# A change to a kernel

A Trainium2 kernel in raw Bass. Each change is traced through the code before it is run; then its result is given, and at the end why.

## The inputs

From the reference program:

~~~python
kernel_name = 'mk_gnn_preln_d2_gnn_r32_d9e01e'
~~~

The reference program's inputs, by name, type and shape:

~~~text
x: float32 [3125, 64]
src: int32 [103125]
dst: int32 [103125]
edge_attr_16: float32 [103125, 16]
edge_type_8: int32 [103125]
edge_weight1: float32 [103125, 1]
L0_gnn_weight: float32 [8, 64, 64]
L0_gnn_h_bias: float32 [64]
L0_gnn_loop_weight: float32 [64, 64]
L1_gnn_weights: float32 [5, 64, 128]
L1_gnn_biases: float32 [5, 64]
L1_gnn_edge_ws: float32 [5, 128, 16]
L1_gnn_edge_bs: float32 [5, 128]
L1_gnn_atts: float32 [5, 2, 128]
~~~

## The kernel

This version passes the check below. Parts that the changes do not touch are left out, as marked.

~~~python
from contextlib import ExitStack, contextmanager
import concourse.bass as bass
from concourse import mybir
ALU = mybir.AluOpType
ACT = mybir.ActivationFunctionType
AX = mybir.AxisListType.X
F32 = mybir.dt.float32
BF16 = mybir.dt.bfloat16
I32 = mybir.dt.int32
U16 = mybir.dt.uint16
P = 128
N, D = 3125, 64
NB = (N + P - 1) // P
NPAD = NB * P
HALF = P // 2
NFULL = N // P
NREST = N - NFULL * P
E = 103125
R = 8
EF = 16
LAYERS, HEADS = 5, 2
NEG_SLOPE = 0.2
LN_EPS = 1e-5
BIG = 1e30
TE, KE = 125, 11
GE = E // (TE * KE)
BUF3 = 3
assert GE * TE * KE == E and GE % BUF3 == 0
G = 8
NG = 104
NT = NG * G
SL = NT * P
GS = G * P
assert NT >= (E + (P - 1) * NB) // P + 1
TURN = 26
NIT = NG // TURN
assert NIT * TURN == NG
NRB = G
TURNS = 4
W_PAY = EF + 4
UNITS = W_PAY // TURNS
ACC = 100
PER_BANK = 5
BANK = 512
NBANK = NB // PER_BANK
EA1 = EF + 1
LOOP = D + HEADS * EA1
XC = HEADS * D + 2 * HEADS
LB = 8
LH = LB // 2
PER_LAYER = 226
FILL_ROWS = SL // P // 16
SB = (NB + 3) // 4
HB = ((NB + 7) // 8, (NB + 3) // 8)
TC = (NT + P - 1) // P
CHUNKS = [(c, min(P, NT - c * P)) for c in range(TC)]
NODE_BATCHES = [(b, min(4, NB - b)) for b in range(0, NB, 4)]
class Order:
    def __init__(self, eng, sem):
        self.eng, self.sem, self.base, self.n = eng, sem, 0, 0
    def step(self, ins):
        self.n += 1
        ins.then_inc(self.sem, 1)
    def settle(self):
        self.eng.wait_ge(self.sem, self.base + self.n)
    def link(self, ins):
        self.step(ins)
        self.settle()
    @contextmanager
    def loop(self, count, per):
        base, n = self.base, self.n
        with self.eng.Fori(0, count) as i:
            self.base, self.n = base + n + i * per, 0
            yield i
            assert self.n == per, (self.n, per)
        self.base, self.n = base, n + count * per
def build_gnn(nc, x, src, dst, edge_attr_16, edge_type_8, edge_weight1, L0_gnn_weight, L0_gnn_h_bias,
              L0_gnn_loop_weight, L1_gnn_weights, L1_gnn_biases, L1_gnn_edge_ws, L1_gnn_edge_bs, L1_gnn_atts, out):
    def dram(name, shape, dt=F32):
        return nc.dram_tensor(name, shape, dt, kind="Internal").ap()
    rows_dram = dram("rows_dram", [GE, 2, TE * KE], U16)
    slots = dram("slots", [SL, W_PAY])
    fill_dram = dram("fill_dram", [SL + NPAD, 4])
    ea_dram = dram("ea_dram", [P, NT * EF])
# ... lines 85 to 90 left out
    with ExitStack() as ctx:
        def sb(name, shape, dt=F32, where=ctx):
            return where.enter_context(nc.sbuf_tensor(name, shape, dt))
        def sem(name):
            return ctx.enter_context(nc.semaphore(name))
        ps = ctx.enter_context(nc.psum_tensor("ps", [P, 8, BANK], F32))
# ... lines 97 to 119 left out
        with ExitStack() as prep:
# ... lines 121 to 125 left out
            hi_hot = sb("hi_hot", [TE, BUF3, KE, NB], BF16, prep)
            payload = sb("payload", [TE, BUF3, KE * W_PAY], F32, prep)
            snap = sb("snap", [P, BUF3, KE + 1, NB], F32, prep)
            picked = sb("picked", [TE, KE, NB], F32, prep)
# ... lines 130 to 132 left out
            before = sb("before", [P, P], F32, prep)
# ... lines 134 to 136 left out
            first = sb("first", [P, NB], F32, prep)
            spare_row = sb("spare_row", [P, NB], F32, prep)
            before16 = sb("before16", [P, P], BF16, prep)
            ones16 = sb("ones16", [P, 1], BF16, prep)
            zeros16 = sb("zeros16", [P, BANK], BF16, prep)
            empty_slots = sb("empty_slots", [P, 4, W_PAY], F32, prep)
            empty_fill = sb("empty_fill", [P, FILL_ROWS, 4], F32, prep)
            w_types = sb("w_types", [D, R * D], F32, prep)
            w_loop = sb("w_loop", [D, D], F32, prep)
            bias_types = sb("bias_types", [P, D], F32, prep)
            tab0_sb = sb("tab0_sb", [P, R * D], F32, prep)
            hT = sb("hT", [D, NPAD], F32, prep)
            hT_block = sb("hT_block", [D, P], F32, prep)
            centred0 = sb("centred0", [P, NB, D], F32, prep)
            with ExitStack() as stage:
                edge_i = sb("edge_i", [GE, 3, KE * TE], I32, stage)
                edge_t = sb("edge_t", [GE, 6, KE, TE], F32, stage)
                part_i = sb("part_i", [GE, 2, KE * TE], I32, stage)
            with ExitStack() as stage:
                row_in = sb("row_in", [P, BUF3, 2, KE * TE], U16, stage)
                lo_hotT = sb("lo_hotT", [P, BUF3, KE, TE], F32, stage)
                same = sb("same", [TE, BUF3, KE, TE], BF16, stage)
        idx_stage = sb("idx_stage", [P, TURN * G], I32)
        ring = sb("ring", [P, TURN * G * P])
        hT_l = ring[0:D, 0:NPAD]
        sumsT = ring[0:LOOP + 1, NPAD:2 * NPAD]
        ring0 = ring[:, 0:TURN * G * D].rearrange("p (t c) -> p t c", c=D)
        left_over = ring[:, TURN * G * D:]
        back_size = 2 * P * W_PAY
        back = left_over[0:NG, 0:back_size].rearrange("p (q c) -> p q c", q=2)
        rest = left_over[:, back_size:]
        iota_tile, blk = rest[:, 0:NT], rest[:, NT:2 * NT]
        off_f = rest[0:1, 2 * NT:4 * NT].rearrange("p (a t) -> p a t", a=2)
        ea_pack = rest[:, 4 * NT:4 * NT + 2 * NG * EF].rearrange("p (q c) -> p q c", q=2)
        ce_size, onehot_size, sums_size = LAYERS * HEADS * NT, 2 * G * P, 2 * G * D
        ce_sb = left_over[:, 0:ce_size].rearrange("p (c t) -> p c t", t=NT)
        onehot0 = left_over[:, ce_size:ce_size + onehot_size].rearrange("p (q t c) -> p q t c", q=2, t=G)
        sums0 = left_over[:, ce_size + onehot_size:ce_size + onehot_size + sums_size].rearrange(
            "p (q t c) -> p q t c", q=2, t=G)
        centred = left_over[:, ce_size + onehot_size + sums_size:][:, 0:NB * D].rearrange("p (b d) -> p b d", d=D)
        ea_in_sb = sb("ea_in_sb", [P, 2, G * EF])
        keep = sb("keep", [NG, GS], BF16)
        keep_neg = sb("keep_neg", [NG, GS], BF16)
        keep_back_neg = sb("keep_back_neg", [NG, GS], BF16)
        head_run = sb("head_run", [NG, GS], BF16)
        head_neg = sb("head_neg", [NG, GS], BF16)
        tail_neg = sb("tail_neg", [NG, GS], BF16)
        row_flags = sb("row_flags", [P, 3, P])
        carry_row = sb("carry_row", [P, P])
        carry_col = sb("carry_col", [P, P])
        carry_in = sb("carry_in", [P, 4])
        with ExitStack() as zero:
            pay = sb("pay", [P, 4, NT], F32, zero)
            idx0 = sb("idx0", [P, NT + TURN * G], I32, zero)
            src_hi = sb("src_hi", [P, NT], F32, zero)
            w_turned = sb("w_turned", [P, LAYERS, D], F32, zero)
            att = sb("att", [P, LAYERS, 2 * HEADS], F32, zero)
            edge_nat = sb("edge_nat", [P, LAYERS, EF], F32, zero)
            edge_bias = sb("edge_bias", [P, LAYERS], F32, zero)
# ... lines 196 to 234 left out
        sj_picked = picked_n[:, 0:LH * G * HEADS * NB].rearrange("p (q u h b) -> p q u h b", q=LH, u=G, h=HEADS)
        loop_messages = picked_n[:, 0:2 * 4 * HEADS * D].rearrange("p (q b h d) -> p q b h d", q=2, h=HEADS, d=D)
        scores, running, total = scores_all[:], run_total[:, 0], run_total[:, 1]
        consts_ready = sem("consts_ready")
        dve_steps = sem("dve_steps")
        act_steps = sem("act_steps")
        pe_steps = sem("pe_steps")
        pool_steps = sem("pool_steps")
        prep_over = sem("prep_over")
        edges_in = sem("edges_in")
        x_in = sem("x_in")
        rows_out = sem("rows_out")
        edge_rows_ready = sem("edge_rows_ready")
        edge_cols_ready = sem("edge_cols_ready")
        edge_turned = sem("edge_turned")
        edge_turn_used = sem("edge_turn_used")
        hist_onehots = sem("hist_onehots")
        hist_used = sem("hist_used")
        hist_read = sem("hist_read")
        prefix_done = sem("prefix_done")
        scat = [sem(f"scat{q}") for q in range(BUF3)]
        rows_in = [sem(f"rows_in{q}") for q in range(BUF3)]
        pos_onehots = sem("pos_onehots")
        pos_masks = sem("pos_masks")
        counts_ready = sem("counts_ready")
        snap_ready = sem("snap_ready")
        looked_up = sem("looked_up")
        pos_ready = sem("pos_ready")
        back_in = [sem(f"back_in{q}") for q in range(2)]
        ea_out = [sem(f"ea_out{q}") for q in range(2)]
        staged = sem("staged")
        gathered = [sem(f"gathered{j}") for j in range(TURN)]
        sums_ready = sem("sums_ready")
        sums_used = sem("sums_used")
        hT_turned = sem("hT_turned")
        w0_in = sem("w0_in")
        h_ready = sem("h_ready")
        loop_done = sem("loop_done")
        acc_read = sem("acc_read")
        back_packed = sem("back_packed")
        back_turned = sem("back_turned")
        block_ready = sem("block_ready")
        tiles_ready = sem("tiles_ready")
        tiles_iota = sem("tiles_iota")
        proj_done = sem("proj_done")
        tab0_out = sem("tab0_out")
        tab0_staged = sem("tab0_staged")
        var_ready = sem("var_ready")
        std_ready = sem("std_ready")
        w1_in = sem("w1_in")
        w1_zeroed = sem("w1_zeroed")
        w1_turned = sem("w1_turned")
        w1_copied = sem("w1_copied")
        w1_products = sem("w1_products")
        edge_att_ready = sem("edge_att_ready")
        edge_att8_in = sem("edge_att8_in")
        ea_back_turned = sem("ea_back_turned")
# ... lines 292 to 346 left out
        nodes_in = [x[0:NFULL * P].rearrange("(b p) d -> p b d", p=P), x[NFULL * P:N]]
        slots_by_row = slots.rearrange("(g u e) w -> u g (e w)", u=G, e=P)
        tab0_rows = tab0.rearrange("n (r d) -> (n r) d", d=D)
        tab0_blocks = tab0.rearrange("(b p) c -> b p c", p=P)
        ring_rows = ring[:].rearrange("p (t c) -> p t c", c=P)
        def by_tile(line):
            whole = (NT // P) * P * P
            return (line[0:whole].rearrange("(c t e) -> t c e", t=P, e=P),
                    line[whole:SL].rearrange("(t e) -> t e", e=P))
        def bank(b, rows, cols, start=0):
            return ps[0:rows, b, start:start + cols]
        def acc_all(c0, c1):
            return ps[:, 0:NBANK, 0:PER_BANK * ACC].rearrange("p k (b c) -> p k b c", c=ACC)[:, :, :, c0:c1]
        @block.gpsimd
        def _(pool):
# ... lines 362 to 376 left out
            pool.wait_ge(init_out, 32)
            def arrived(semaphore, value):
                pool.wait_ge(semaphore, value)
                order.settle()
                order.step(nc.gpsimd.tensor_tensor(gate[:], gate[:], gate[:], ALU.add))
            with order.loop(GE // BUF3, BUF3) as i:
                for q in range(BUF3):
                    arrived(pos_ready, i * BUF3 + q + 1)
                    for k in range(KE):
                        pool.indirect_dma_start(
                            slots, bass.IndirectOffsetOnAxis(ap=pos[:, q, k:k + 1], axis=0),
                            payload[:, q, k * W_PAY:(k + 1) * W_PAY], None).then_inc(scat[q], 16)
            pool.wait_ge(prep_over, 1)
            nc.gpsimd.iota(iota_tile[:], [[1, G], [G, NG]], base=0, channel_multiplier=0,
                           allow_small_or_imprecise_dtypes=True).then_inc(tiles_iota, 1)
            def gather(table, ring_rows, it):
                for j in range(TURN):
                    arrived(staged, it * TURN + j + 1)
                    for t in range(j * G, (j + 1) * G):
                        pool.indirect_dma_start(
                            ring_rows[:, t, :], None, table,
                            bass.IndirectOffsetOnAxis(ap=idx_stage[:, t:t + 1], axis=0),
                        ).then_inc(gathered[j], 16)
# ... lines 400 to 402 left out
            with order.loop(LAYERS, 2 + NG) as l:
                arrived(fill_ready, l + 1)
                for b in range(NB):
                    pool.indirect_dma_start(
                        fill_dram, bass.IndirectOffsetOnAxis(ap=start_row[:, b:b + 1], axis=0),
                        node_terms[:, b, :], None).then_inc(fill_out, 16)
                arrived(tab1_out, l * 16 + 16)
                with order.loop(NIT, TURN) as i:
                    gather(tab1, ring_rows, (l + 1) * NIT + i)
        @block.sync
        def _(sp):
# ... lines 414 to 422 left out
                         L0_gnn_weight.rearrange("r i o -> i r o")).then_inc(w0_in, 16)
            sp.dma_start(w_loop[:], L0_gnn_loop_weight).then_inc(w0_in, 16)
            sp.dma_start(bias_types[:], L0_gnn_h_bias.partition_broadcast(P)).then_inc(w0_in, 16)
            sp.wait_ge(empty_ready, 1)
            sp.dma_start(slots.rearrange("(p r c) w -> p r (c w)", p=P, c=4),
                         empty_slots[:].rearrange("p c w -> p (c w)").unsqueeze(1)
                         .to_broadcast([P, SL // (4 * P), 4 * W_PAY])).then_inc(init_out, 16)
            sp.dma_start(fill_dram[0:SL].rearrange("(p a r) c -> p a (r c)", p=P, r=FILL_ROWS),
                         empty_fill[:].rearrange("p r c -> p (r c)").unsqueeze(1)
                         .to_broadcast([P, SL // P // FILL_ROWS, FILL_ROWS * 4])).then_inc(init_out, 16)
            sp.wait_ge(edge_rows_ready, 2)
            sp.dma_start(rows_dram.rearrange("g a k -> g (a k)"),
                         rows16[:].rearrange("g a k -> g (a k)")).then_inc(rows_out, 16)
            sp.wait_ge(rows_out, 16)
            sp.wait_ge(edge_turn_used, KE)
            rows_flat = rows_dram.rearrange("g a k -> (g a k)")
            with sp.Fori(0, GE // BUF3) as i:
                for q in range(BUF3):
                    sp.wait_ge(payload_free, i * BUF3 + q + 1)
                    sp.dma_start(row_in[:, q, :, :].rearrange("p a k -> p (a k)"),
                                 rows_flat[bass.ds((i * BUF3 + q) * (2 * KE * TE), 2 * KE * TE)]
                                 .partition_broadcast(P)).then_inc(rows_in[q], 16)
                    sp.dma_start(payload[:, q, :].rearrange("e (k w) -> e k w", w=W_PAY)[:, :, 0:EF],
                                 edge_attr_16.rearrange("(g k e) f -> g e k f", k=KE, e=TE)
                                 [bass.ds(i * BUF3 + q, 1)].rearrange("o e k f -> (o e) k f")
                                 ).then_inc(rows_in[q], 16)
            sp.wait_ge(prep_over, 1)
            sp.wait_ge(tab0_out, 16 * (NB + 1))
            with sp.Fori(0, NRB // 2) as i:
                for q in range(2):
                    sp.wait_ge(back_packed, (i * 2 + q + 1) * UNITS)
                    sp.dma_start(back[:, q, :],
                                 slots_by_row[bass.ds(i * 2 + q, 1)].rearrange("o g c -> (o g) c")).then_inc(back_in[q], 16)
            sp.wait_ge(w1_zeroed, 1)
            sp.dma_start(w_ext[:, :, 0:HEADS * D], L1_gnn_weights.rearrange("l i o -> i l o")).then_inc(w1_in, 16)
            sp.dma_start(edge_nat[:], L1_gnn_edge_ws.rearrange("l c f -> c l f")).then_inc(w1_in, 16)
            sp.dma_start(w_out[LOOP:LOOP + 1, :, :], L1_gnn_biases.unsqueeze(0)).then_inc(w1_in, 16)
            with nc.allow_non_contiguous_dma(reason="small weights, turned"):
                sp.dma_start(edge_bias[:], L1_gnn_edge_bs.rearrange("l c -> c l")).then_inc(w1_in, 16)
                for h in range(HEADS):
                    for side in range(2):
                        sp.dma_start(att[h * D:(h + 1) * D, :, side * HEADS + h],
                                     L1_gnn_atts[:, h, side * D:(side + 1) * D].rearrange("l c -> c l")).then_inc(w1_in, 16)
                    for l in range(LAYERS):
                        sp.dma_start(w_out[D + h * EA1:D + h * EA1 + EF, l, :],
                                     L1_gnn_edge_ws[l, h * D:(h + 1) * D, :].rearrange("c f -> f c")).then_inc(w1_in, 16)
                    sp.dma_start(w_out[D + h * EA1 + EF:D + (h + 1) * EA1, :, :],
                                 L1_gnn_edge_bs[:, h * D:(h + 1) * D].unsqueeze(0)).then_inc(w1_in, 16)
            sp.wait_ge(edge_att_ready, 1)
            for k in range(G):
                sp.dma_start(edge_att8[k * EF:(k + 1) * EF, k, :], edge_att[:]).then_inc(edge_att8_in, 16)
            sp.wait_ge(keys_ready, 1)
            whole, left = by_tile(lo_dram)
            sp.dma_start(whole, lo16[:, 0:NT // P, :]).then_inc(keys_out, 16)
            sp.dma_start(left, lo16[0:NT % P, NT // P, :]).then_inc(keys_out, 16)
            with nc.allow_non_contiguous_dma(reason="the slots beside each row"):
                sp.dma_start(keys[1:NG, 0:1], keys[0:NG - 1, GS:GS + 1]).then_inc(keys_in, 16)
                sp.dma_start(keys[0:NG - 1, GS + 1:GS + 2], keys[1:NG, 1:2]).then_inc(keys_in, 16)
            def load_features(turns, i, j):
                sp.wait_ge(ea_used, turns * TURN + j + 1)
                sp.dma_start(ea_in_sb[:, j % 2, :],
                             ea_dram[:, bass.ds(i * (TURN * G * EF) + j * G * EF, G * EF)]).then_inc(ea_in[j % 2], 16)
            lo_rows = lo_dram.rearrange("(g s) -> g s", g=NG)
            sp.wait_ge(keys_out, 32)
            sp.wait_ge(ea_out[0], 16 * (NRB // 2 + 1))
            sp.wait_ge(ea_out[1], 16 * (NRB // 2 + 1))
            with sp.Fori(0, NIT) as i:
                for j in range(TURN):
                    sp.wait_ge(hots_made, i * TURN + j + 1)
# ... lines 492 to 495 left out
            sp.wait_ge(hots_out[1], 16 + 32 * (NG // 2))
            with sp.Fori(0, LAYERS) as l:
                with sp.Fori(0, NG // LB) as i:
                    for q in range(LB // 2):
                        if q == 0:
# ... lines 501 to 506 left out
                        sp.dma_start(hi_hot_n[:, pair, :],
                                     hihot_dram[bass.ds(i * LB + 2 * q, 2)].rearrange("g p s -> p g s")
                                     ).then_inc(hots_in[q], 16)
                with sp.Fori(0, NIT) as i:
                    for j in range(TURN):
                        load_features((l + 1) * NIT + i, i, j)
# ... lines 513 to 517 left out
        def _(pe):
# ... lines 519 to 527 left out
            nc.tensor.matmul(bank(6, HALF, 2 * NB), zeros16[:, 0:HALF], zeros16[:, 0:2 * NB],
                             start=True, stop=True).then_inc(hist_used, BUF3)
            with pe.Fori(0, GE // BUF3) as i:
                for q in range(BUF3):
                    pe.wait_ge(hist_onehots, i * BUF3 + q + 1)
# ... lines 533 to 569 left out
            for q in range(2):
                pe.wait_ge(hT_ready[q], HB[q])
            for b in range(NB):
                mm = nc.tensor.matmul(bank(b // 8, P, D, (b % 8) * D), hT[:, b * P:(b + 1) * P], w_loop[:],
                                      start=True, stop=True)
            mm.then_inc(loop_done, 1)
            pe.wait_ge(acc_read, 1)
            def project(b):
                pe.wait_ge(block_ready, b + 1)
                nc.tensor.matmul(bank(7, P, R * D), hT_block[:], w_types[:],
                                 start=True, stop=True).then_inc(proj_done, 1)
            with pe.Fori(0, GE // BUF3 - 1) as i:
                project(i)
                positions(i + 1)
            project(NB - 1)
            def turn_lines(columns, b0, done):
                for c, rows in CHUNKS:
                    mm = nc.tensor.transpose(bank(b0 + c // 4, rows, P, (c % 4) * P), columns[:, c * P:c * P + rows], ident[:])
                mm.then_inc(done, 1)
            def turn_rows(columns, b0, done):
                for u in range(G):
                    mm = nc.tensor.transpose(bank(b0 + u // 4, NG, P, (u % 4) * P), columns[:, u * NG:(u + 1) * NG], ident[:])
                mm.then_inc(done, 1)
            def arrived(semaphore, value, b):
                pe.wait_ge(semaphore, value)
                nc.tensor.matmul(bank(b, P, 1, BANK - 1), nothing16[:], nothing16[:, 0:1], start=True, stop=True)
            columns_of = back.rearrange("g q (e w) -> g q w e", w=W_PAY)
            pe.wait_ge(prep_over, 1)
            with pe.Fori(0, NRB // 2) as i:
                for q in range(2):
                    pe.wait_ge(back_in[q], i * 16 + 16)
                    for k in range(UNITS):
                        arrived(back_packed, (i * 2 + q + 1) * UNITS + k + 1, k)
                        for w in range(TURNS):
                            mm = nc.tensor.transpose(bank(k, P, NG, w * NG), columns_of[:, q, k * TURNS + w, :],
                                                     ident[0:NG, 0:NG])
                        mm.then_inc(back_turned, 1)
            def zero_acc(waits):
                pe.wait_ge(acc_read, waits)
                for k in range(NBANK):
                    mm = nc.tensor.matmul(bank(k, P, PER_BANK * ACC), zeros[:, 0:P], zeros[:, 0:PER_BANK * ACC],
                                          start=True, stop=True)
                mm.then_inc(sums_used, 2)
            def edge_products(i, j):
                q = j % 2
                pe.wait_ge(ea_in[q], i * (8 * TURN) + (j // 2 + 1) * 16)
                nc.tensor.transpose(bank(5, P, P, q * P), ea_in_sb[:, q, :], ident[:]).then_inc(ea_back_turned, 1)
                arrived(ea_turned_ready, i * TURN + j + 1, 6)
                nc.tensor.matmul(bank(6, P, G * LAYERS * HEADS, q * P), ea_turned[:, q, :],
                                 edge_att8[:].rearrange("p k c -> p (k c)"), start=True, stop=True).then_inc(ce_done, 1)
            def add_up(onehot, sums_in, turn, i):
                for j in range(TURN):
                    q = j % 2
                    width = sums_in.shape[3]
                    if width == D:
                        edge_products(i, j)
                    _, offs = nc.values_load_multi_w_load_instructions(
                        tile_off[0:1, bass.ds(i * (TURN * G) + j * G, G)], engines=[mybir.EngineType.PE],
                        min_val=0, max_val=(NBANK - 1) * BANK + (PER_BANK - 1) * ACC)
                    pe.wait_ge(sums_ready, turn * TURN + j + 1)
                    for u in range(G):
                        mm = nc.tensor.matmul(
                            ps[:].rearrange("p k c -> p (k c)")[:, bass.ds(offs[u], width)],
                            onehot[:, q, u, :], sums_in[:, q, u, :],
                            start=False, stop=True, skip_group_check=True)
                    mm.then_inc(sums_used, 1)
            pe.wait_ge(w1_in, 16 * (4 + 2 * HEADS + HEADS * (LAYERS + 1)))
            pe.wait_ge(back_packed, (NRB + 2) * UNITS)
            for l in range(LAYERS):
                mm = nc.tensor.transpose(bank(5, P, D, l * D), w_ext[:, l, 0:HEADS * D], ident[0:D, 0:D])
            mm.then_inc(w1_turned, 1)
            pe.wait_ge(w1_copied, 1)
            for l in range(LAYERS):
                nc.tensor.matmul(bank(6, D, 2 * HEADS, l * 2 * HEADS), w_turned[:, l, :], att[:, l, :], start=True, stop=True)
                nc.tensor.matmul(bank(6, EF, HEADS, 32 + l * HEADS), edge_nat[:, l, :], att[:, l, HEADS:2 * HEADS],
                                 start=True, stop=True)
                mm = nc.tensor.matmul(bank(6, P, HEADS, 64 + l * HEADS), edge_bias[:, l:l + 1].to_broadcast([P, P]),
                                      att[:, l, HEADS:2 * HEADS], start=True, stop=True)
            mm.then_inc(w1_products, 1)
            turn_rows(pay[:, 1, :], 0, keys_turned)
            turn_lines(pay[:, 2, :], 2, keys_turned)
            pe.wait_ge(edge_att8_in, 16 * G)
            for k in range(2):
                pe.wait_ge(flags_cols, k + 1)
                nc.tensor.transpose(bank(7, 4, P, k * P), carry_col[:, 0:4], ident[:]).then_inc(flags_turned, 1)
            pe.wait_ge(keys_ready, 1)
            zero_acc(1)
            pe.wait_ge(tiles_ready, 1)
            with pe.Fori(0, NIT) as i:
                add_up(onehot0, sums0, i, i)
            pe.wait_ge(h_ready, 2)
            for n, (b0, nb) in enumerate(NODE_BATCHES):
                if n >= 2:
                    pe.wait_ge(hT_done, n - 1)
                for b in range(b0, b0 + nb):
                    mm = nc.tensor.transpose(bank(5 + n % 2, D, P, (b - b0) * P), h_sb[:, b, :], ident[:])
                mm.then_inc(hT_turned, 1)
            pe.wait_ge(hT_done, 2)
            with pe.Fori(0, LAYERS) as l:
                layer_w = w_ext[:, bass.ds(l, 1), :].rearrange("i o c -> i (o c)")
                for n, (b0, nb) in enumerate(NODE_BATCHES):
                    arrived(hT_done, l * SB + n + 1, 4)
                    for b in range(b0, b0 + nb):
                        mm = nc.tensor.matmul(bank(4, P, 2 * HEADS, b * 2 * HEADS), hT_l[:, b * P:(b + 1) * P],
                                              layer_w[:, HEADS * D:XC], start=True, stop=True)
                mm.then_inc(at_done, 1)
                for n, (b0, nb) in enumerate(NODE_BATCHES):
                    if n >= 4:
                        arrived(xt_copied, l * SB + n - 3, n % 4)
                    for b in range(b0, b0 + nb):
                        mm = nc.tensor.matmul(bank(n % 4, P, HEADS * D, (b - b0) * HEADS * D), hT_l[:, b * P:(b + 1) * P],
                                              layer_w[:, 0:HEADS * D], start=True, stop=True)
                    mm.then_inc(xt_done, 1)
                arrived(s_src_ready, l + 1, 4)
                with pe.Fori(0, NG // LB) as i:
                    for q in range(LB):
                        if q % 2 == 0:
# ... lines 687 to 695 left out
                pe.wait_ge(xt_copied, l * SB + SB)
                arrived(vals_ready, l + 1, 0)
                for h in range(HEADS):
                    turn_rows(slot_vals[:, h, :], 2 * h, vals_turned)
# ... lines 700 to 704 left out
                for h in range(HEADS):
                    arrived(weights_ready, l * HEADS + h + 1, 2 * h)
                    for u in range(G):
                        mm = nc.tensor.transpose(bank(2 * h + u // 4, P, NG, (u % 4) * NG), scores[:, h, u * P:(u + 1) * P],
                                                 ident[0:NG, 0:NG])
                    mm.then_inc(wturned, 1)
                arrived(loops_ready, l + 1, 4)
                for h in range(HEADS):
                    for u in range(G):
                        mm = nc.tensor.transpose(bank(4 + 2 * h + u // 4, P, NG, (u % 4) * NG),
                                                 filled[0:NG, u * P:(u + 1) * P, HEADS + h], ident[0:NG, 0:NG])
                    mm.then_inc(loops_turned, 1)
                arrived(wcopied, l * HEADS + HEADS, 0)
                arrived(loops_copied, l * HEADS + HEADS, 0)
                for k in range(NBANK):
                    nc.tensor.matmul(bank(k, P, PER_BANK * ACC), zeros[:, 0:P], zeros[:, 0:PER_BANK * ACC],
                                     start=True, stop=True)
                with pe.Fori(0, NIT) as i:
                    add_up(onehot[:], sums_in[:], (l + 1) * NIT + i, i)
                for n in range(SB + 1):
                    if n < SB:
                        b0, nb = NODE_BATCHES[n]
                        if n >= 2:
                            pe.wait_ge(sumsT_ready, l * SB + n - 1)
                        arrived(sums_full, l * SB + n + 1, 5 + n % 2)
                        for b in range(b0, b0 + nb):
                            mm = nc.tensor.transpose(bank(5 + n % 2, LOOP + 1, P, (b - b0) * P),
                                                     sums[:, b, 0:LOOP + 1], ident[:])
                        mm.then_inc(sums_turned, 1)
                    if n > 0:
                        b0, nb = NODE_BATCHES[n - 1]
                        if n > 4:
                            pe.wait_ge(hT_done, (l + 1) * SB + n - 4)
                        arrived(sumsT_ready, l * SB + n, (n - 1) % 4)
                        nc.tensor.matmul(bank((n - 1) % 4, D, nb * P), w_out_l[:], sumsT[:, b0 * P:(b0 + nb) * P],
                                         start=True, stop=True).then_inc(outT_done, 1)
# ... lines 741 to 746 left out
        def _(dve):
            order = Order(dve, dve_steps)
            V = nc.vector
# ... lines 750 to 793 left out
            def edge_onehots(g, q):
                V.tensor_tensor(lo_hot[:, q, :, :], iota16[0:TE, :].unsqueeze(1).to_broadcast([TE, KE, P]),
                                edge_parts[:, 0, bass.ds(g, 1), :].rearrange("e o k -> e (o k)")
                                .unsqueeze(2).to_broadcast([TE, KE, P]), ALU.is_equal)
                return V.tensor_tensor(hi_hot[:, q, :, :], iota16[0:TE, 0:NB].unsqueeze(1).to_broadcast([TE, KE, NB]),
                                       edge_parts[:, 1, bass.ds(g, 1), :].rearrange("e o k -> e (o k)")
                                       .unsqueeze(2).to_broadcast([TE, KE, NB]), ALU.is_equal)
            with dve.Fori(0, GE // BUF3) as i:
                for q in range(BUF3):
                    dve.wait_ge(hist_used, i * BUF3 + q + 1)
# ... lines 804 to 828 left out
            def positions(i):
                for q in range(BUF3):
# ... lines 831 to 840 left out
                    V.tensor_tensor(same[:, q, :, :], same[:, q, :, :],
                                    before16[0:TE, 0:TE].unsqueeze(1).to_broadcast([TE, KE, TE]),
                                    ALU.mult).then_inc(pos_masks, 1)
                    V.tensor_copy(payload[:, q, :].rearrange("e (k w) -> e k w", w=W_PAY)[:, :, EF:W_PAY],
                                  edge_c[:, 0:4, bass.ds(g, 1), :].rearrange("e a o k -> e (o k) a"))
                    dve.wait_ge(counts_ready, g + 1)
# ... lines 847 to 857 left out
            for n, (b0, nb) in enumerate(NODE_BATCHES):
                dve.wait_ge(hT_turned, n + 1)
                V.tensor_copy(hT[:, b0 * P:(b0 + nb) * P], bank(6 + n % 2, D, nb * P)).then_inc(hT_ready[n % 2], 1)
            dve.wait_ge(loop_done, 1)
            V.tensor_tensor(x_res[:].rearrange("p b d -> p (b d)"), x_res[:].rearrange("p b d -> p (b d)"),
                            ps[:].rearrange("p k c -> p (k c)")[:, 0:NB * D], ALU.add).then_inc(acc_read, 1)
            dve.wait_ge(w0_in, 48)
            V.memset(gate2[:], 0.0).then_inc(tab0_out, 16)
            dve.wait_ge(tab0_out, 16)
            V.tensor_copy(hT_block[:], hT[:, 0:P]).then_inc(block_ready, 1)
            def add_bias(b):
                dve.wait_ge(proj_done, b + 1)
                dve.wait_ge(tab0_out, b * 16 + 16)
                V.tensor_tensor(tab0_sb[:].rearrange("p (r d) -> p r d", d=D),
                                bank(7, P, R * D).rearrange("p (r d) -> p r d", d=D),
                                bias_types[:].unsqueeze(1).to_broadcast([P, R, D]), ALU.add).then_inc(tab0_staged, 1)
            with order.loop(GE // BUF3 - 1, 3 * BUF3) as i:
                positions(i + 1)
                add_bias(i)
                V.tensor_scalar(hT_block[:], hT[:, bass.ds((i + 1) * P, P)], 0.0, None, ALU.add).then_inc(block_ready, 1)
            add_bias(NB - 1)
            for q in range(BUF3):
                dve.wait_ge(scat[q], GE // BUF3 * 16 * KE)
            order.link(V.memset(gate2[:], 0.0))
            V.memset(gate2[:], 0.0).then_inc(prep_over, 1)
            dve.wait_ge(prep_over, 1)
            V.memset(edge_att8[:], 0.0)
            V.memset(att[:], 0.0).then_inc(w1_zeroed, 1)
            V.memset(ea_pack[:, :, 0:1], 0.0).then_inc(back_packed, 2 * UNITS)
            for q in range(2):
                V.memset(gate2[:], 0.0).then_inc(ea_out[q], 16)
                dve.wait_ge(ea_out[q], 16)
            with dve.Fori(0, NRB // 2) as i:
                for q in range(2):
                    for k in range(UNITS):
                        u = i * 2 + q
                        dve.wait_ge(back_turned, u * UNITS + k + 1)
                        turned = bank(k, P, TURNS * NG).rearrange("p (w g) -> p w g", g=NG)
                        if k == 0:
                            dve.wait_ge(ea_out[q], i * 16 + 16)
                        if k < EF // TURNS:
                            features = ea_pack[:, q, :].rearrange("p (g f) -> p f g", f=EF)
                            V.tensor_scalar(features[:, k * TURNS:(k + 1) * TURNS, :], turned, 0.0, None,
                                            ALU.add).then_inc(back_packed, 1)
                        else:
                            V.tensor_scalar(pay[:, :, bass.ds(u * NG, NG)], turned, 0.0, None, ALU.add).then_inc(back_packed, 1)
            dve.wait_ge(back_packed, (NRB + 2) * UNITS)
            order.step(V.scalar_tensor_tensor(out=idx0_f[:], in0=pay[:, 2, :], scalar=float(R), in1=pay[:, 3, :],
                                              op0=ALU.mult, op1=ALU.add))
            order.step(V.tensor_copy(idx[:, 0:NT], pay[:, 2, :]))
            order.step(V.tensor_copy(idx[:, NT:], pay[:, 2, 0:TURN * G]))
            order.link(V.tensor_copy(idx0[:, NT:], pay[:, 2, 0:TURN * G]))
            order.link(V.tensor_copy(idx0[:, 0:NT], idx0_f[:]))
            V.tensor_copy(idx_stage[:], idx0[:, 0:TURN * G]).then_inc(staged, TURN)
            dve.wait_ge(tiles_iota, 1)
            order.link(V.tensor_scalar(blk[:], iota_tile[:], tile0[:, 1:2], None, ALU.is_ge))
            for b in range(2, NB):
                order.link(V.scalar_tensor_tensor(out=blk[:], in0=iota_tile[:], scalar=tile0[:, b:b + 1], in1=blk[:],
                                                  op0=ALU.is_ge, op1=ALU.add))
            order.step(V.scalar_tensor_tensor(out=rel[:], in0=blk[:], scalar=-float(P), in1=pay[:, 1, :],
                                              op0=ALU.mult, op1=ALU.add))
            order.link(V.tensor_scalar(off_f[:, 0, :], blk[0:1, :], float(PER_BANK), None, ALU.is_ge))
            for k in range(2, NBANK):
                order.link(V.scalar_tensor_tensor(out=off_f[:, 0, :], in0=blk[0:1, :], scalar=float(PER_BANK * k),
                                                  in1=off_f[:, 0, :], op0=ALU.is_ge, op1=ALU.add))
            order.link(V.tensor_scalar(off_f[:, 0, :], off_f[:, 0, :], float(BANK - PER_BANK * ACC), None, ALU.mult))
            order.link(V.scalar_tensor_tensor(out=off_f[:, 1, :], in0=blk[0:1, :], scalar=float(ACC),
                                              in1=off_f[:, 0, :], op0=ALU.mult, op1=ALU.add))
            V.tensor_copy(tile_off[:], off_f[:, 1, :]).then_inc(tiles_ready, 1)
            dve.wait_ge(w1_turned, 1)
            V.tensor_copy(w_turned[:].rearrange("p l d -> p (l d)"), bank(5, P, LAYERS * D)).then_inc(w1_copied, 1)
            dve.wait_ge(w1_products, 1)
            V.tensor_copy(w_ext[:, :, HEADS * D:XC], bank(6, D, LAYERS * 2 * HEADS).rearrange("p (l c) -> p l c", l=LAYERS))
            V.tensor_scalar(w_out[0:D, :, :], ident[0:D, 0:D].unsqueeze(1).to_broadcast([D, LAYERS, D]),
                            1.0 / HEADS, None, ALU.mult)
# ... lines 933 to 964 left out
            for free, count in ((ea_used, 2), (hots_made, 2), (hots_out[0], 16), (hots_out[1], 16)):
                V.memset(gate2[:], 0.0).then_inc(free, count)
                dve.wait_ge(free, count)
            with dve.Fori(0, NIT) as i:
                for j in range(TURN):
                    q = j % 2
# ... lines 971 to 1020 left out
            def spread_back(values, spread, r, l):
                for h in range(HEADS):
                    order.step(V.tensor_tensor_scan(spread[:, h, ::-1], keep_back_neg[:, ::-1], values[:, h, ::-1], -BIG,
                                                    ALU.add, ALU.max))
                order.settle()
                carry(spread[:, :, 0], HEADS, 2, True, -BIG, r, l)
                for h in range(HEADS):
                    order.step(V.scalar_tensor_tensor(out=spread[:, h, :], in0=tail_neg[:], scalar=carry_in[0:NG, h:h + 1],
                                                      in1=spread[:, h, :], op0=ALU.add, op1=ALU.max))
                order.settle()
# ... lines 1031 to 1167 left out
            dve.wait_ge(last_done, 1)
            V.tensor_tensor(x_res[:].rearrange("p b d -> p (b d)"), x_res[:].rearrange("p b d -> p (b d)"),
                            ps[:].rearrange("p k c -> p (k c)")[:, 0:NB * D], ALU.add).then_inc(x_done, 1)
        @block.scalar
        def _(act):
            order = Order(act, act_steps)
            act.wait_ge(consts_ready, 1)
            order.link(nc.scalar.copy(gate_act[:, 0:1], ones[:, 0:1]))
            nc.scalar.copy(gate_act[:, 1:2], gate_act[:, 0:1]).then_inc(payload_free, BUF3)
            def free_payload(i, q):
                act.wait_ge(payload_free, i * BUF3 + q + BUF3)
                act.wait_ge(scat[q], i * (16 * KE) + 16 * KE)
                nc.scalar.copy(gate_act[:, 1:2], gate_act[:, 0:1]).then_inc(payload_free, 1)
            def store_table(b):
                act.wait_ge(tab0_staged, b + 1)
                act.dma_start(tab0_blocks[bass.ds(b, 1)].rearrange("o p c -> (o p) c"), tab0_sb[:]).then_inc(tab0_out, 16)
            act.wait_ge(var_ready, 1)
            nc.scalar.activation(var[:], var[:], ACT.Sqrt).then_inc(std_ready, 1)
            for q in range(BUF3):
                free_payload(0, q)
            with act.Fori(0, GE // BUF3 - 1) as i:
                free_payload(i + 1, 0)
                free_payload(i + 1, 1)
                store_table(i)
                free_payload(i + 1, 2)
            store_table(NB - 1)
            with act.Fori(0, NRB // 2) as i:
                for q in range(2):
                    act.wait_ge(back_packed, (i * 2 + q + 3) * UNITS)
                    act.dma_start(ea_dram[:, bass.ds((i * 2 + q) * (NG * EF), NG * EF)], ea_pack[:, q, :]).then_inc(ea_out[q], 16)
            with act.Fori(0, NIT) as i:
                for j in range(TURN):
                    act.wait_ge(hots_made, i * TURN + j + 3)
                    act.dma_start(lohot_dram[bass.ds(i * TURN + j, 1)].rearrange("o p s -> (o p) s"),
                                  lo_hot0[:, j % 2, :]).then_inc(hots_out[j % 2], 16)
                    act.dma_start(hihot_dram[bass.ds(i * TURN + j, 1)].rearrange("o p s -> (o p) s"),
                                  hi_hot0[:, j % 2, :]).then_inc(hots_out[j % 2], 16)
            act.wait_ge(ce_filled, 1)
            act.dma_start(ce_dram.rearrange("l p c -> p l c"),
                          ce_sb.rearrange("p (l h) t -> p l (h t)", h=HEADS)).then_inc(ce_out, 16)
            act.wait_ge(var_ready, 2)
            nc.scalar.activation(var[:], var[:], ACT.Sqrt).then_inc(std_ready, 1)
            act.wait_ge(ce_out, 16)
            def arrived(semaphore, value):
                act.wait_ge(semaphore, value)
                order.settle()
                order.step(nc.scalar.copy(gate_act[:, 1:2], gate_act[:, 0:1]))
            with order.loop(LAYERS, 1) as l:
                for n, (b0, nb) in enumerate(NODE_BATCHES):
                    act.wait_ge(xt_done, l * SB + n + 1)
                    nc.scalar.copy(xt_sb[:, b0:b0 + nb, :].rearrange("p b c -> p (b c)"),
                                   bank(n % 4, P, nb * HEADS * D)).then_inc(xt_copied, 1)
                    if n == 0:
                        act.dma_start(slot_vals[:].rearrange("p h t -> p (h t)"),
                                      ce_dram[bass.ds(l, 1)].rearrange("o p c -> (o p) c")).then_inc(ce_in, 16)
                nc.scalar.copy(w_out_l[:], w_out[:, bass.ds(l, 1), :].rearrange("k o c -> k (o c)"))
                act.wait_ge(xt_copied, l * SB + SB)
# ... lines 1225 to 1228 left out
                act.dma_start(filled[0:NG].rearrange("g s c -> g (s c)"),
                              fill_dram[0:SL].rearrange("(g s) c -> g (s c)", g=NG)).then_inc(fill_in, 16)
                arrived(shifted, l + 1)
                nc.scalar.activation(scores, scores, ACT.Exp)
                loops = filled[0:NG, :, HEADS:]
# ... lines 1234 to 1243 left out
_OUTS = [((N, D), "float32")]
_INS = ["x", "src", "dst", "edge_attr_16", "edge_type_8", "edge_weight1", "L0_gnn_weight", "L0_gnn_h_bias",
        "L0_gnn_loop_weight", "L1_gnn_weights", "L1_gnn_biases", "L1_gnn_edge_ws", "L1_gnn_edge_bs", "L1_gnn_atts"]
def kernel(**inputs):
# ... lines 1248 to 1253 left out
    for name in _INS:
        a = _np.ascontiguousarray(inputs[name])
        arrays[f"in_{name}_dram"] = a
        args.append(nc.dram_tensor(f"in_{name}_dram", a.shape, _mybir.dt.from_np(a.dtype), kind="ExternalInput").ap())
    for i, (shape, dtype) in enumerate(_OUTS):
        dt = _mybir.dt.from_np(_np.dtype(dtype))
        args.append(nc.dram_tensor(f"out_{i}_dram", shape, dt, kind="ExternalOutput").ap())
# ... lines 1261 to 1264 left out
~~~

## The check

Each version is built for the chip and then run in the instruction-level simulator with its race detector on. The run must end, and the outputs must be finite and agree with the reference within bounds. A version can fail by a data race, a semaphore race, a deadlock, NaN or inf, wrong values, a read of memory that it has not written, or a refusal by the build. The simulator fills memory that was never written with NaN and refuses most reads of bytes that still belong to an earlier tile.

## Change 1, to the kernel above

~~~diff
--- before.py
+++ after.py
@@ -37,6 +37,7 @@
 assert NIT * TURN == NG
 NRB = G
 TURNS = 4
+BACK = 4
 W_PAY = EF + 4
 UNITS = W_PAY // TURNS
 ACC = 100
@@ -162,9 +163,8 @@
         sumsT = ring[0:LOOP + 1, NPAD:2 * NPAD]
         ring0 = ring[:, 0:TURN * G * D].rearrange("p (t c) -> p t c", c=D)
         left_over = ring[:, TURN * G * D:]
-        back_size = 2 * P * W_PAY
-        back = left_over[0:NG, 0:back_size].rearrange("p (q c) -> p q c", q=2)
-        rest = left_over[:, back_size:]
+        back = ring[0:NG, 0:BACK * P * W_PAY].rearrange("p (q c) -> p q c", q=BACK)
+        rest = left_over[:, 2 * P * W_PAY:]
         iota_tile, blk = rest[:, 0:NT], rest[:, NT:2 * NT]
         off_f = rest[0:1, 2 * NT:4 * NT].rearrange("p (a t) -> p a t", a=2)
         ea_pack = rest[:, 4 * NT:4 * NT + 2 * NG * EF].rearrange("p (q c) -> p q c", q=2)
@@ -260,7 +260,7 @@
         snap_ready = sem("snap_ready")
         looked_up = sem("looked_up")
         pos_ready = sem("pos_ready")
-        back_in = [sem(f"back_in{q}") for q in range(2)]
+        back_in = [sem(f"back_in{q}") for q in range(BACK)]
         ea_out = [sem(f"ea_out{q}") for q in range(2)]
         staged = sem("staged")
         gathered = [sem(f"gathered{j}") for j in range(TURN)]
@@ -448,11 +448,11 @@
                                  ).then_inc(rows_in[q], 16)
             sp.wait_ge(prep_over, 1)
             sp.wait_ge(tab0_out, 16 * (NB + 1))
-            with sp.Fori(0, NRB // 2) as i:
-                for q in range(2):
-                    sp.wait_ge(back_packed, (i * 2 + q + 1) * UNITS)
+            with sp.Fori(0, NRB // BACK) as i:
+                for q in range(BACK):
+                    sp.wait_ge(back_packed, (i * BACK + q + 1) * UNITS)
                     sp.dma_start(back[:, q, :],
-                                 slots_by_row[bass.ds(i * 2 + q, 1)].rearrange("o g c -> (o g) c")).then_inc(back_in[q], 16)
+                                 slots_by_row[bass.ds(i * BACK + q, 1)].rearrange("o g c -> (o g) c")).then_inc(back_in[q], 16)
             sp.wait_ge(w1_zeroed, 1)
             sp.dma_start(w_ext[:, :, 0:HEADS * D], L1_gnn_weights.rearrange("l i o -> i l o")).then_inc(w1_in, 16)
             sp.dma_start(edge_nat[:], L1_gnn_edge_ws.rearrange("l c f -> c l f")).then_inc(w1_in, 16)
@@ -595,11 +595,11 @@
                 nc.tensor.matmul(bank(b, P, 1, BANK - 1), nothing16[:], nothing16[:, 0:1], start=True, stop=True)
             columns_of = back.rearrange("g q (e w) -> g q w e", w=W_PAY)
             pe.wait_ge(prep_over, 1)
-            with pe.Fori(0, NRB // 2) as i:
-                for q in range(2):
+            with pe.Fori(0, NRB // BACK) as i:
+                for q in range(BACK):
                     pe.wait_ge(back_in[q], i * 16 + 16)
                     for k in range(UNITS):
-                        arrived(back_packed, (i * 2 + q + 1) * UNITS + k + 1, k)
+                        arrived(back_packed, (i * BACK + q + BACK - 1) * UNITS + k + 1, k)
                         for w in range(TURNS):
                             mm = nc.tensor.transpose(bank(k, P, NG, w * NG), columns_of[:, q, k * TURNS + w, :],
                                                      ident[0:NG, 0:NG])
@@ -634,7 +634,7 @@
                             start=False, stop=True, skip_group_check=True)
                     mm.then_inc(sums_used, 1)
             pe.wait_ge(w1_in, 16 * (4 + 2 * HEADS + HEADS * (LAYERS + 1)))
-            pe.wait_ge(back_packed, (NRB + 2) * UNITS)
+            pe.wait_ge(back_packed, (NRB + BACK) * UNITS)
             for l in range(LAYERS):
                 mm = nc.tensor.transpose(bank(5, P, D, l * D), w_ext[:, l, 0:HEADS * D], ident[0:D, 0:D])
             mm.then_inc(w1_turned, 1)
@@ -883,7 +883,7 @@
             dve.wait_ge(prep_over, 1)
             V.memset(edge_att8[:], 0.0)
             V.memset(att[:], 0.0).then_inc(w1_zeroed, 1)
-            V.memset(ea_pack[:, :, 0:1], 0.0).then_inc(back_packed, 2 * UNITS)
+            V.memset(ea_pack[:, :, 0:1], 0.0).then_inc(back_packed, BACK * UNITS)
             for q in range(2):
                 V.memset(gate2[:], 0.0).then_inc(ea_out[q], 16)
                 dve.wait_ge(ea_out[q], 16)
@@ -901,7 +901,7 @@
                                             ALU.add).then_inc(back_packed, 1)
                         else:
                             V.tensor_scalar(pay[:, :, bass.ds(u * NG, NG)], turned, 0.0, None, ALU.add).then_inc(back_packed, 1)
-            dve.wait_ge(back_packed, (NRB + 2) * UNITS)
+            dve.wait_ge(back_packed, (NRB + BACK) * UNITS)
             order.step(V.scalar_tensor_tensor(out=idx0_f[:], in0=pay[:, 2, :], scalar=float(R), in1=pay[:, 3, :],
                                               op0=ALU.mult, op1=ALU.add))
             order.step(V.tensor_copy(idx[:, 0:NT], pay[:, 2, :]))
@@ -1193,7 +1193,7 @@
             store_table(NB - 1)
             with act.Fori(0, NRB // 2) as i:
                 for q in range(2):
-                    act.wait_ge(back_packed, (i * 2 + q + 3) * UNITS)
+                    act.wait_ge(back_packed, (i * 2 + q + BACK + 1) * UNITS)
                     act.dma_start(ea_dram[:, bass.ds((i * 2 + q) * (NG * EF), NG * EF)], ea_pack[:, q, :]).then_inc(ea_out[q], 16)
             with act.Fori(0, NIT) as i:
                 for j in range(TURN):
~~~

### Trace

1. The diff, hunk by hunk.
   - The constant `BACK = 4` is new.
   - `back` moves from `left_over[0:NG, 0:5120]` to `ring[0:NG, 0:10240]`, with 4 slots of 2560 columns. `rest` keeps its offset, `2 * P * W_PAY` = 5120 into `left_over`.
   - `back_in` grows from 2 to 4 semaphores.
   - The sync load loop runs 2 trips of 4, and waits on `back_packed` for `(i*BACK+q+1)*UNITS`.
   - The tensor loop runs 2 trips of 4, with the bank guard `(i*BACK+q+BACK-1)*UNITS+k+1`.
   - The final waits on the tensor and vector engines become `(NRB+BACK)*UNITS`.
   - The seed on `back_packed` becomes `BACK*UNITS`.
   - The scalar engine's store wait becomes `(i*2+q+BACK+1)*UNITS`.

2. Geometry. `ring` has 26·8·128 = 26624 columns. `left_over` starts at TURN·G·D = 13312. The new `back` takes 4·128·20 = 10240 columns, which is below 13312. So it lies entirely under `ring0` and touches none of `iota_tile`, `blk`, `off_f` or `ea_pack`, which start at 13312+5120 = 18432 as before. Nothing grows in SBUF. Each slot is [104, 2560] against the source `o g c` of [104, 128·20], so the shapes agree. `columns_of` gives [104, 128] per (q, w), as before.

3. Sync engine counts. UNITS = 5 and the seed is 20. Let u = i·4+q. The waits for u=0..3 are 5, 10, 15 and 20, all met by the seed. For u=4 the wait is 25, which is the seed plus the five packs of unit 0. Slot 0 was last used by unit 0, so it is free then. For u=7 the wait is 40 = 20+4·5, so unit 3 is packed and slot 3 is free. Each pack follows the vector engine's wait on `back_turned`, and that increment sits on the transpose itself. MATMULs complete in program order by the Trainium skill's tensor engine page, so the last of four transposes covers the other three.

4. Tensor engine counts. The wait on `back_in[q]` is 16 in trip 0 and 32 in trip 1, and each semaphore gets two loads. Could loads share a semaphore and blur the count? Slot q's second load is issued only after unit q is packed, which follows the wait on its first 16, so at most one load per semaphore is in flight.

5. Bank guard. Bank k is reused by every unit, not every fourth one, so a deeper load ring must not loosen it. For u=0 the wait is 15+k+1, at most 20, met by the seed. For u=1 it is 20+k+1, which is pack k of unit 0. For u=4 it is 35+k+1 = 20+15+k+1, pack k of unit 3. For u=7 it is 50+k+1 = 20+30+k+1, pack k of unit 6. The guard demands exactly the previous reader of that bank.

6. Vector loop, left at `NRB // 2` trips of 2. Does the mismatch with 2 trips of 4 matter? Its u = i*2+q runs 0..7 and waits on `back_turned` for u·5+k+1. The tensor engine gives one increment per (u,k) in the same order, 40 in all. This loop never indexes `back`. `ea_pack[:, q, :]` is still two-deep, guarded by `ea_out[q]` at i·16+16, so the parity remains consistent.

7. Scalar store. The wait is (u+5)·5. For u=0 it is 25, the seed plus all of unit 0. For u=7 it is 60. The old form was 10+(u+1)·5 and the new one is 20+(u+1)·5, so the features are complete before each store. The stores' increments let the vector engine proceed at u=2: the store of unit 0 needs 25, reached without unit 2, so no cycle arises.

8. Final value: 20+40 = 60 = (8+4)·5. Both final waits ask for 60. `zero_acc`, `w1_turned` and the rest follow on the tensor engine as before. No printed wait on `back_packed` keeps the old seed.

9. Does the layer-0 gather into `ring0` overwrite `back` too early? The gather begins with `arrived(staged, it * TURN + j + 1)`. The vector engine increments `staged` by `V.tensor_copy(idx_stage[:], ...)`, after `dve.wait_ge(back_packed, (NRB + BACK) * UNITS)` and the index copies. At 60 every unit has been transposed, hence every load has landed and every read of `back` is over. The chain is load, `back_in`, transpose, `back_turned`, pack, `back_packed`, `staged`, gather, with a semaphore at each engine crossing. The other views of the low columns, `hT_l`, `sumsT` and `ring_rows`, belong to the layers after layer 0. Closed.

10. The low part of `ring` reuses the bytes of `prep`, and the loads are now its earliest writers. Which prep buffers can still be live?
    - `tab0_sb` is read by the scalar engine's store. The vector engine does not wait for the last one, but the sync engine has `sp.wait_ge(tab0_out, 16 * (NB + 1))` = 416 = 16+25·16, so all 25 stores are done.
    - `payload` and `pos` are read by the scatters. The vector engine waits `scat[q]` for 25·16·11 on each before `prep_over`, and sync waits `prep_over`.
    - `hT_block` and `w_types` are read by the last projection. `add_bias(NB - 1)` waits `proj_done` at 25 before `prep_over`.
    - `hT` is read by matmuls under `loop_done` and by the vector engine's copies ahead of that projection.
    - `empty_slots` and `empty_fill` are sources of the `init_out` transfers. Pool waits 32 before scattering, so `scat` covers them.
    - Bodies of `positions` are partly left out. Their tensor reads precede the last projection in queue order, and the vector engine's own work comes before the `prep_over` memset and its `order.link`.

11. Unwritten data: each slot is fully loaded over partitions 0..103 before its transpose, and the transposes take `ident[0:NG, 0:NG]`, so partitions above 103 are not read. Two more semaphores come out of the 256 on the core, of which some are reserved. An increment of 20 by one compute instruction is smaller than the `staged` increment of TURN = 26.

12. Could the seed be met ambiguously? Sync's waits 5..20 are met by one increment of 20. Above that, only the vector engine's ordered packs add to it. Scalar and tensor waits likewise see one incrementing engine.

13. Forecast: all the shifted counts agree and the change should pass. The riskiest new access is the sync load into the low `ring` columns over old prep bytes. It is closed by `sp.wait_ge(tab0_out, 16 * (NB + 1))` with the `prep_over` wait. What remains is a hidden view of the low ring or a hidden wait on `back_packed`.

Verdict before the run: it passes the check (chance of passing: 90 in 100).

### Result

The version passed the check.

## Why change 1 passed

A near version failed with a data race:

~~~text
RaceCondition: Single-core race (core 0)
WRITE(ring) without proper synchronization with prior op READ(tab0_sb) that updates tab0_out to 416, but this WRITE only waited on tab0_out >= 400. The prior op is SDMA packets on HWDGE queue of Activation (qActDynamicHW) engines 0,1,2,3,4,5,6,7,8,9,10,11,12,13,14,15 (#24 on engine 0).
Prior Instruction I-13550 : ACT DMACopy wait:S[tab0_staged]>=25 out=[dt.float32@tab0_set+1572864:[[512, 128], [1, 512]]] in=[dt.float32@tab0_sb_set:[[512, 128], [1, 512]]] queue=qActDynamicHW mode=Copy oob_is_err=True cce_op=AluOpType.bypass single_packet=False ant_dge_precooked=True  update:S[tab0_out]+=16
[cut]
~~~

From that version to this one:

~~~diff
--- before.py
+++ after.py
@@ -165,5 +165,5 @@
         left_over = ring[:, TURN * G * D:]
         back = ring[0:NG, 0:BACK * P * W_PAY].rearrange("p (q c) -> p q c", q=BACK)
-        rest = left_over
+        rest = left_over[:, 2 * P * W_PAY:]
         iota_tile, blk = rest[:, 0:NT], rest[:, NT:2 * NT]
         off_f = rest[0:1, 2 * NT:4 * NT].rearrange("p (a t) -> p a t", a=2)
~~~

The easiest place to break was the reuse of prep bytes under `ring` while the last table store still reads `tab0_sb`. That store raises `tab0_out` to 16 + 25·16 = 416. The vector engine waits only for 24·16 + 16 = 400 in `add_bias(NB - 1)` before it signals `prep_over`, so anything gated by `prep_over` alone may run beside the store.

Of two lines, the second keeps this right. The new `back` loads follow `sp.wait_ge(tab0_out, 16 * (NB + 1))`, which is 416. `rest = left_over[:, 2 * P * W_PAY:]` keeps `iota_tile` at columns 18432 to 19263, where it was in the passing kernel.

The near version has `rest = left_over`, so every view of `rest` drops by 5120 columns and `iota_tile` starts at 13312. Its message names a WRITE(ring) against the READ(tab0_sb) that raises `tab0_out` to 416, with only 400 waited for. The writer is cut off. It is likely Pool's `iota`, or else the `memset` of `ea_pack`, since both follow `prep_over` without 416. The later packs inherit 416 through `back_in` and `back_turned`.

The rule, from the message, is that a write over reused bytes must be synchronized with the last asynchronous reader. The code supplies the counts.

On a chip. No chip run of this version is shown, and a pass in the simulator leaves that open.

The trace in hindsight. The forecast was right. Step 10 supplies one half: the vector engine lacks the last store's wait. Step 2 supplies the other half by holding `rest` at 18432, though it does not say that the writers of `rest` lack that wait.

The recount agrees: 10240 is below 13312, the bank guard at u=7 is 50+k+1, and the final count is 60.

Step 10 rested partly on left-out lines, the bodies of `positions` and the rest of the prep buffers. The pass settles, for the simulator only, step 13's doubt about a hidden view or a hidden wait.

To carry over. When a view over reused memory moves or a buffer is rebased, check each first writer of the new range, on its own engine, for a wait on the last DMA that reads the old bytes; a general phase signal may be one store short.
